# A change to a kernel

A Trainium2 kernel in raw Bass. Each change is traced through the code before it is run; then its result is given, and at the end why.

## The inputs

From the reference program:

~~~python
kernel_name = 'mk_gnn_resnorm_d4_gnn_r16_0a25a1'
~~~

The reference program's inputs, by name, type and shape:

~~~text
x: float32 [3125, 256]
src: int32 [53125]
dst: int32 [53125]
edge_type_3: int32 [53125]
edge_type_8: int32 [53125]
edge_weight: float32 [53125]
node_type_4: int32 [3125]
L0_gnn_W: float32 [256, 256]
L0_gnn_M: float32 [256, 256]
L1_gnn_W0: float32 [256, 256]
L1_gnn_al0: float32 [4, 64]
L1_gnn_ar0: float32 [4, 64]
L1_gnn_b0: float32 [256]
L1_gnn_W1: float32 [256, 256]
L1_gnn_al1: float32 [4, 64]
L1_gnn_ar1: float32 [4, 64]
L1_gnn_b1: float32 [256]
L2_gnn_W_Q: float32 [3, 4, 8, 32, 32]
L2_gnn_W_K: float32 [3, 4, 8, 32, 32]
L2_gnn_W_V: float32 [3, 4, 8, 32, 32]
L2_gnn_W_E: float32 [3, 3, 8, 32, 32]
L2_gnn_mu: float32 [3, 8, 3]
L2_gnn_Wo: float32 [3, 256, 256]
L2_gnn_bo: float32 [3, 256]
L2_gnn_ln1_g: float32 [3, 256]
L2_gnn_ln1_b: float32 [3, 256]
L2_gnn_ln2_g: float32 [3, 256]
L2_gnn_ln2_b: float32 [3, 256]
L2_gnn_w1: float32 [3, 256, 1024]
L2_gnn_b1: float32 [3, 1024]
L2_gnn_w2: float32 [3, 1024, 256]
L2_gnn_b2: float32 [3, 256]
L2_gnn_out_g: float32 [256]
L2_gnn_out_b: float32 [256]
L3_gnn_weight: float32 [8, 8192]
~~~

## The kernel

This version passes the check below. Parts that the changes do not touch are left out, as marked.

~~~python
from contextlib import ExitStack, contextmanager
import numpy as np
import concourse.bass as bass
from concourse import mybir
F32 = mybir.dt.float32
BF16 = mybir.dt.bfloat16
I32 = mybir.dt.int32
ALU = mybir.AluOpType
ACT = mybir.ActivationFunctionType
AX = mybir.AxisListType
P = 128
N = 3125
D = 256
E = 53125
T = -(-N // P)
# ... lines 16 to 18 left out
EP, EJ = 128, 416
RG, RP = 4, 104
SORT_J = 16
NSORT = EJ // SORT_J
EXTRA = EP * EJ - E
LASTCOL = EP - EXTRA
PAIRS = (E + 255 * T) // 256
# ... lines 26 to 43 left out
class Link:
    def __init__(self, eng, sem, idle=None):
        self.idle = idle
        self.eng, self.sem, self.base, self.n, self.i, self.per = eng, sem, 0, 0, None, 0
    def do(self, ins):
        ins.then_inc(self.sem, 1)
        self.n += 1
        return self.n
    def wait(self, at=None):
        v = self.base + (self.n if at is None else at)
        self.eng.wait_ge(self.sem, v if self.i is None else self.i * self.per + v)
    def step(self, ins):
        self.do(ins)
        self.wait()
    def alone(self):
        self.eng.sem_inc(self.idle, 1)
    @contextmanager
    def loop(self, count, per):
        self.base, self.n = self.base + self.n, 0
# ... lines 63 to 68 left out
def build(nc, io):
# ... lines 70 to 80 left out
    def keep(name, shape, dt=F32):
        return outer.enter_context(nc.sbuf_tensor(name, shape, dt))
    iota_row = keep("iota_row", [P, P])
    ident = keep("ident", [P, P])
# ... lines 85 to 87 left out
    X = keep("X", [P, T + 1, D])
# ... lines 89 to 91 left out
    tile_q = keep("tile_q", [1, PAIRS + 2], I32)
# ... lines 93 to 96 left out
    def stage():
        with nc.cleanup_on_exit():
            with ExitStack() as st:
                class S:
                    def sb(self, name, shape, dt=F32):
                        return st.enter_context(nc.sbuf_tensor(nc.make_name(name, True), shape, dt))
                    def ps(self, name, shape, dt=F32):
                        return st.enter_context(nc.psum_tensor(nc.make_name(name, True), shape, dt))
                    def sem(self, name):
                        return nc.alloc_semaphore(nc.make_name(name, True))
                yield S()
        nc.all_engine_barrier()
# ... lines 109 to 114 left out
    def bc(ap, axis, n):
        v = ap.unsqueeze(axis)
        shape = list(v.shape)
        shape[axis] = n
        return v.to_broadcast(shape)
    with stage() as s:
        s_c, s_z, s_i = s.sem("c"), s.sem("z"), s.sem("i")
        io_i = s.sb("io_i", [P, P], I32)
        io_p = s.sb("io_p", [P, 1], I32)
        with nc.Block() as blk:
            @blk.gpsimd
            def _(e):
                nc.gpsimd.iota(io_i[:, :], pattern=[[1, P]], base=0, channel_multiplier=0).then_inc(s_i, 1)
                nc.gpsimd.iota(io_p[:, :], pattern=[[0, 1]], base=0, channel_multiplier=1).then_inc(s_i, 1)
                nc.gpsimd.memset(ident[:, :], 0.0).then_inc(s_z, 1)
                e.wait_ge(s_z, 1)
                nc.gpsimd.affine_select(out=ident[:, :], in_=ident[:, :], compare_op=ALU.not_equal, fill=1.0,
                                        base=0, pattern=[[-1, P]], channel_multiplier=1).then_inc(s_c, 1)
            @blk.vector
            def _(e):
                nc.vector.memset(eps_c[:, :], EPS)
                nc.vector.memset(tile_q[:, PAIRS:], 0)
                nc.vector.memset(lo_s[:, CH:], -1.0)
                nc.vector.memset(X[:, T - 1:, :], 0.0)
                e.wait_ge(s_i, 2)
                nc.vector.tensor_copy(part_c[:, :], io_p[:, :])
                nc.vector.tensor_copy(iota_row[:, :], io_i[:, :])
                e.wait_ge(s_c, 1)
                nc.vector.tensor_copy(ident_b[:, :], ident[:, :])
    with ExitStack() as sorting:
        def skeep(name, shape, dt=F32):
            return sorting.enter_context(nc.sbuf_tensor(name, shape, dt))
# ... lines 147 to 149 left out
        with stage() as s:
# ... lines 151 to 155 left out
            s_in, s_p, s_r, s_v, s_t, s_pad, s_fill, s_d = (s.sem(n) for n in ("in", "p", "r", "v", "t", "pad", "fill", "d"))
            most, whole = (RG - 1) * RP * EP, (EJ - 1) * EP
            with nc.Block() as blk:
                @blk.scalar
                def _(e):
                    e.wait_ge(s_fill, 2)
                    for to, name in ((rows_i[:, 2, :], "edge_type_3"), (rows_i[:, 3, :], "edge_type_8"), (rows[:, F_W, :], "edge_weight")):
                        e.dma_start(to[:, 0:(RG - 1) * EP].rearrange("p (g e) -> p g e", g=RG - 1),
                                    io[name][0:most].rearrange("(g p e) -> p g e", g=RG - 1, p=RP)).then_inc(s_in, 16)
                        e.dma_start(to[0:RP - 1, (RG - 1) * EP:RG * EP],
                                    io[name][most:whole].rearrange("(p e) -> p e", p=RP - 1)).then_inc(s_in, 16)
                        e.dma_start(to[RP - 1:RP, (RG - 1) * EP:(RG - 1) * EP + LASTCOL],
                                    io[name][whole:E].unsqueeze(0)).then_inc(s_in, 16)
                    e.wait_ge(s_in, 240)
                    e.dma_start(X[:, 0:T - 1, :], io["x"][0:(T - 1) * P, :].rearrange("(t p) d -> p t d", p=P)
                                ).then_inc(s_d, 16)
                    e.dma_start(X[0:TAIL, T - 1, :], io["x"][(T - 1) * P:N, :]).then_inc(s_d, 16)
                    e.wait_ge(s_d, 32)
                @blk.sync
                def _(e):
                    def load(to, name):
                        e.dma_start(to[:, 0:(RG - 1) * EP].rearrange("p (g e) -> p g e", g=RG - 1),
                                    io[name][0:most].rearrange("(g p e) -> p g e", g=RG - 1, p=RP)).then_inc(s_in, 16)
                        e.dma_start(to[0:RP - 1, (RG - 1) * EP:RG * EP],
                                    io[name][most:whole].rearrange("(p e) -> p e", p=RP - 1)).then_inc(s_in, 16)
                        e.dma_start(to[RP - 1:RP, (RG - 1) * EP:(RG - 1) * EP + LASTCOL],
                                    io[name][whole:E].unsqueeze(0)).then_inc(s_in, 16)
                    e.wait_ge(s_fill, 2)
                    load(rows_i[:, 0, :], "src")
                    load(rows_i[:, 1, :], "dst")
                    e.wait_ge(s_p, 2)
                    e.dma_start(rec[0:CH * P, :].rearrange("(p c) f -> p (c f)", p=P), pad[:, :]).then_inc(s_pad, 16)
                    e.wait_ge(s_pad, 16)
                @blk.vector
                def _(e):
                    L = Link(e, s_v)
# ... lines 192 to 202 left out
                    L.do(nc.vector.tensor_scalar(tmp_i[:, 1, :], rows_i[:, 1, :], 7, None, ALU.logical_shift_right))
                    L.wait()
                    L.do(nc.vector.tensor_copy(rows[:, F_LO, :], tmp_i[:, 0, :]))
                    L.do(nc.vector.tensor_copy(rows[:, 6, :], tmp_i[:, 1, :]))
                    for k, f in ((2, F_I3), (3, F_I8)):
                        L.do(nc.vector.scalar_tensor_tensor(rows[:, f, :], rows_i[:, k, :], float(NP),
                                                            rows[:, F_SRC, :], ALU.mult, ALU.add))
                    L.wait()
                    e.sem_inc(s_r, 1)
                    for f in range(7):
                        e.wait_ge(s_t, f + 1)
                        o = hi_c[:, :] if f == 6 else R[:, :, f]
                        L.do(nc.vector.tensor_copy(o, ptr[f][:, 0:EJ]))
                    L.wait()
                    L.step(nc.vector.tensor_tensor(oh_hi[:, :, :], bc(iota_row[0:EP, 0:T], 1, EJ), bc(hi_c[:, :], 2, T),
                                                   ALU.is_equal))
                @blk.tensor
                def _(e):
                    e.wait_ge(s_r, 1)
                    for f in range(7):
                        for g in range(RG):
# ... lines 224 to 232 stand in the diff
            s_o, s_m, s_e = (s.sem(n) for n in ("o", "m", "e"))
            with nc.Block() as blk:
                @blk.vector
                def _(e):
                    e.sem_inc(s_m, 2)
                    def step(u, par, i):
                        e.wait_ge(s_m, u + 1)
                        nc.vector.tensor_tensor(oh[:, par, :, :], bc(iota_row[0:EP, :], 1, SORT_J),
                                                bc(R[:, bass.ds(u * SORT_J, SORT_J), F_LO], 2, P), ALU.is_equal
                                                ).then_inc(s_o, 1)
                    steps(e, NSORT, step)
                @blk.tensor
                def _(e):
                    def step(u, par, i):
                        e.wait_ge(s_o, u + 1)
                        e.wait_ge(s_e, u + 1)
                        for k in range(SORT_J):
                            last = nc.tensor.matmul(pc[par][:, k * T:(k + 1) * T], oh[:, par, k, :],
                                                    oh_hi[:, bass.ds(u * SORT_J + k, 1), :].rearrange("p a t -> p (a t)"),
                                                    start=True, stop=True)
                        last.then_inc(s_m, 1)
                    steps(e, NSORT, step)
                @blk.scalar
                def _(e):
# ... lines 257 to 263 stand in the diff
            tot = s.sb("tot", [P, T])
            base = s.sb("base", [P, T])
            pairs_i = s.sb("pairs_i", [P, T], I32)
            pairs = s.sb("pairs", [P, T])
# ... lines 268 to 320 stand in the diff
            oht = s.sb("oht", [P, SORT_J, P])
            tri = s.sb("tri", [EP, EP])
            eq = s.sb("eq", [EP, SORT_J, EP], BF16)
            dcol = s.sb("dcol", [EP, SORT_J])
            same = s.sb("same", [EP, SORT_J])
            sel = s.sb("sel", [EP, SORT_J, T])
            spos = s.sb("spos", [EP, SORT_J])
            slot = s.sb("slot", [EP, EJ], I32)
            beyond = s.sb("beyond", [EP, 1])
            W = s.sb("W", [P, 2, 2, D])
            xT = s.sb("xT", [P, 2, D])
            ys = s.sb("ys", [P, 2, D])
            beyond_h = s.sb("beyond_h", [P, D])
            ty_i = s.sb("ty_i", [T, P], I32)
            ty_r = s.sb("ty_r", [T, P])
            pt = [s.ps(f"pt{k}", [P, 8, P], BF16) for k in range(2)]
            pl = s.ps("pl", [EP, 512])
            px = s.ps("px", [P, 512])
            py = s.ps("py", [P, 512])
            pw = s.ps("pw", [P, 512])
            pty = s.ps("pty", [P, 512])
            s_tri, s_o, s_t, s_a, s_l, s_v, s_f, s_r, s_go, s_out = (
                s.sem(n) for n in ("tri", "o", "t", "a", "l", "v", "f", "r", "go", "out"))
            s_w, s_xt, s_xe, s_py, s_pw, s_ey, s_ew, s_ti, s_tz, s_tr, s_tt, s_ab = (
                s.sem(n) for n in ("w", "xt", "xe", "py", "pw", "ey", "ew", "ti", "tz", "tr", "tt", "ab"))
            s_d = [s.sem("d0"), s.sem("d1")]
            s_yo = [s.sem("yo0"), s.sem("yo1")]
            with nc.Block() as blk:
                @blk.sync
                def _(e):
                    def load(u):
                        if u >= 2:
                            e.wait_ge(s_f, u - 1)
                        n = SORT_J * EP if u < NSORT - 1 else SORT_J * EP - EXTRA
                        e.dma_start(drow[:, u % 2, :, :].rearrange("p j e -> p (j e)")[:, 0:n],
                                    io["dst"][u * SORT_J * EP:u * SORT_J * EP + n].unsqueeze(0)
# ... lines 357 to 376 left out
                def _(e):
                    def products(t):
                        if t == 0:
                            e.wait_ge(s_w, 32)
                        e.wait_ge(s_xe, t + 1)
                        for a, (bank, done, free) in enumerate(((pw, s_pw, s_ew), (py, s_py, s_ey))):
                            if t:
                                e.wait_ge(free, t)
                            for h in range(2):
                                last = nc.tensor.matmul(bank[:, 0:D], xT[:, t % 2, h * P:(h + 1) * P], W[:, a, h, :],
                                                        start=(h == 0), stop=(h == 1))
                            last.then_inc(done, 1)
                    for u in range(NSORT):
                        e.wait_ge(s_o, u + 1)
# ... lines 391 to 397 stand in the diff
                            e.wait_ge(s_xe, u)
                        for h in range(2):
# ... lines 400 to 406 stand in the diff
                                                    pref[:, :, u * SORT_J + k:u * SORT_J + k + 1].rearrange("p t a -> p (t a)"),
                                                    start=True, stop=True)
                        last.then_inc(s_l, 1)
                        if u:
                            products(u - 1)
                    products(NSORT - 1)
                @blk.scalar
                def _(e):
                    def rows(t):
                        e.wait_ge(s_pw, t + 1)
                        nc.scalar.copy(H[:, t, :] if t < T else beyond_h[:, :], pw[:, 0:D]).then_inc(s_ew, 1)
# ... lines 418 to 420 left out
                        nc.scalar.copy(ys[:, t % 2, :], py[:, 0:D]).then_inc(s_ey, 1)
                    for u in range(NSORT):
                        for k in range(SORT_J):
                            last = nc.scalar.activation(ab[:, k, :], iota_row[0:EP, :], ACT.Abs, scale=-1.0,
                                                        bias=R[:, u * SORT_J + k, F_LO:F_LO + 1])
                        last.then_inc(s_ab, 1)
                        e.wait_ge(s_ab, u + 1)
                        if u:
                            e.wait_ge(s_t, u)
                        nc.scalar.activation(oh[:, :, :], ab[:, :, :], ACT.Relu, scale=-1.0, bias=1.0).then_inc(s_o, 1)
                        e.wait_ge(s_t, u + 1)
                        for k in range(2):
                            last = nc.scalar.copy(oht[:, 8 * k:8 * k + 8, 0:EP], pt[k][:, :, 0:EP])
                        last.then_inc(s_a, 1)
                        e.wait_ge(s_xt, u + 1)
                        nc.scalar.copy(xT[:, u % 2, :], px[:, 0:D]).then_inc(s_xe, 1)
                        if u:
                            rows(u - 1)
                    rows(NSORT - 1)
                @blk.vector
# ... lines 441 to 451 stand in the diff
                        if u == 3:
                            e.wait_ge(s_tt, 1)
                            for t in range(NT):
                                L.do(nc.vector.tensor_scalar(masks[:, :, t], pty[:, 0:T], float(t), None, ALU.is_equal))
                        if last:
                            L.step(nc.vector.memset(drow[:, u % 2, SORT_J - 1, LASTCOL:EP], -1))
                        e.wait_ge(s_d[u % 2], u // 2 * 16 + 16)
                        for k in range(SORT_J):
                            L.do(nc.vector.scalar_tensor_tensor(eq[:, k, :], drow[:, u % 2, k, :], dcol[:, k:k + 1], tri[:, :],
                                                                ALU.is_equal, ALU.mult, accum_out=same[:, k:k + 1]))
                        e.wait_ge(s_l, u + 1)
                        L.step(nc.vector.tensor_tensor(sel[:, :, :], pl[:, 0:SORT_J * T].rearrange("p (j t) -> p j t", t=T),
                                                       oh_hi[:, j0:j0 + SORT_J, :], ALU.mult))
                        L.step(nc.vector.tensor_reduce(spos[:, :], sel[:, :, :], AX.X, ALU.add))
                        e.sem_inc(s_f, 1)
                        if last:
                            L.step(nc.vector.tensor_tensor(spos[:, SORT_J - 1:SORT_J], spos[:, SORT_J - 1:SORT_J], beyond[:, :],
                                                           ALU.add))
                        nc.vector.tensor_tensor(slot[:, j0:j0 + SORT_J], spos[:, :], same[:, :], ALU.add).then_inc(s_r, 1)
# ... lines 471 to 476 stand in the diff
                                            pattern=[[-1, EP]], channel_multiplier=1).then_inc(s_tri, 1)
                    nc.gpsimd.memset(beyond[:, :], 0.0).then_inc(s_tri, 1)
                    e.wait_ge(s_tri, 3)
                    nc.gpsimd.affine_select(out=beyond[:, :], in_=beyond[:, :], compare_op=ALU.is_gt, fill=float(CH * P),
                                            base=LASTCOL, pattern=[[0, 1]], channel_multiplier=-1).then_inc(s_tri, 1)
                    for u in range(NSORT):
                        e.wait_ge(s_r, u + 1)
                        e.sem_inc(s_go, 1)
                        for j in range(u * SORT_J, (u + 1) * SORT_J):
                            nc.gpsimd.indirect_dma_start(
                                out=rec, out_offset=bass.IndirectOffsetOnAxis(ap=slot[:, j:j + 1], axis=0),
                                in_=R[:, j, :], in_offset=None).then_inc(s_out, 16)
                    e.wait_ge(s_out, 16 * EJ)
# ... lines 490 to 496 left out
    def tiles_of(e_type, u):
        _, vals = nc.values_load_multi_w_load_instructions(
            tile_q[0:1, bass.ds(u * (BODY // 2), BODY // 2)], engines=[e_type], min_val=0, max_val=T - 1,
# ... lines 500 to 504 left out
    ORDER_V_SUMS = order("W0 t W1 A0 A1 W2 A2 A3 W3 B L A4 A5 A6 D1 A7 D2 D3")
    ORDER_T_DOTS = order("l G0 G1 Q2 G2 G3 Q3 G4 G5 N0 G6 C1 G7 N1 C2 C3 C4")
    ORDER_T_SUMS = order("l G0 G1 N0 G2 G3 N1 G4 C1 G5 G6 N2 G7 N3 C2 C3 C4")
    def attend(Qs, heads, row, at_k, idx, table, scratch, plus=None):
# ... lines 509 to 513 left out
        with stage() as s:
# ... lines 515 to 528 left out
            if plus is not None:
                bb = s.sb("bb", [P, D])
                s_bb = s.sem("bb")
# ... lines 532 to 536 left out
            (s_go, s_oh, s_ev, s_q, s_mul, s_red, s_T1, s_G, s_Gm, s_eg, s_sub, s_exp, s_T4, s_T5, s_fac, s_ex, s_m, s_pp,
             s_acc, s_d, s_ma, s_ab, s_ac) = (s.sem(n) for n in (
                 "go", "oh", "ev", "q", "mul", "red", "T1", "G", "Gm", "eg", "sub", "exp", "T4", "T5", "fac", "ex", "m", "pp",
                 "acc", "d", "ma", "ab", "ac"))
            s_g = [[s.sem(f"g{b}{q}") for q in range(NQ)] for b in range(RW)]
            s_lo = [s.sem(f"lo{k}") for k in range(LOB)]
            with nc.Block() as blk:
                @blk.sync
                def _(e):
                    if plus is not None:
                        e.dma_start(bb[:, :], plus[1].unsqueeze(0).to_broadcast([P, D])).then_inc(s_bb, 16)
                    for k in range(2 * NW):
                        if k >= LOB:
                            e.wait_ge(s_q, 2 * (k - LOB + 1))
                        e.dma_start(oht[:, k % LOB, :], lo_row[:, k * NHALF:(k + 1) * NHALF].to_broadcast([P, NHALF])
                                    ).then_inc(s_lo[k % LOB], 16)
                @blk.gpsimd
                def _(e):
                    for w in range(NW):
                        for q in range(NQ):
                            if w >= RW:
                                e.wait_ge(s_pp, (w + 2 - RW) * NPR + (2 * q + 2))
                                e.sem_inc(s_go, 1)
                            for c in range(4 * q, 4 * q + 4):
                                nc.gpsimd.indirect_dma_start(
                                    out=ring[:, w % RW, c, :], out_offset=None, in_=table,
                                    in_offset=bass.IndirectOffsetOnAxis(ap=idx[:, w * WC + c:w * WC + c + 1], axis=0)
                                    ).then_inc(s_g[w % RW][q], 16)
                @blk.tensor
                def _(e):
                    e.sem_inc(s_pp, 2 * NPR)
# ... lines 568 to 588 left out
                    def T1(w):
                        e.wait_ge(s_red, ((w + 1) * NQ + 2) if dots else w + 3)
                        nc.tensor.transpose(sc_t, scw[:, w % 2, :, :].rearrange("p h c -> p (h c)"), ident[:, :]).then_inc(s_T1, 1)
# ... lines 592 to 595 left out
                    def T4(w):
                        e.wait_ge(s_exp, w + 1)
                        nc.tensor.transpose(sc_t, S1, ident[:, :]).then_inc(s_T4, 1)
                        e.wait_ge(s_eg, w + 1)
                        nc.tensor.transpose(ex_t, S1, ident[:, :]).then_inc(s_T5, 1)
# ... lines 601 to 607 left out
                    def agg(w, p):
# ... lines 609 to 612 left out
                        e.wait_ge(s_m, w * NQ + p // 2 + 1)
# ... lines 614 to 637 left out
                def _(e):
# ... lines 639 to 656 left out
                    for w in range(NW):
# ... lines 658 to 668 left out
                        nc.scalar.copy(ring[:, w % RW, :, D:W8], ex_t.rearrange("p (h c) -> p c h", h=HD)).then_inc(s_ex, 1)
                @blk.vector
                def _(e):
                    C, M = Link(e, s_d), Link(e, s_ma)
                    e.sem_inc(s_mul, 2)
                    e.sem_inc(s_red, 2)
                    e.sem_inc(s_acc, 2)
                    C.do(nc.vector.memset(inF[:, :, :], -BIG))
                    C.do(nc.vector.memset(inR[:, :, :], -BIG))
                    C.wait()
# ... lines 679 to 682 left out
                    def dot(w, q):
# ... lines 684 to 686 left out
                        nc.vector.tensor_tensor(prod[:, q % 2, :, :], ring[:, w % RW, 4 * q:4 * q + 4, at_k:at_k + D],
                                                pq[q % 2][:, :].rearrange("p (c d) -> p c d", c=4), ALU.mult).then_inc(s_mul, 1)
                    def red(w, q):
                        e.wait_ge(s_mul, w * NQ + q + 3)
                        nc.vector.tensor_reduce(scw[:, w % 2, :, 4 * q:4 * q + 4].rearrange("p h c -> p c h"),
                                                prod[:, q % 2, :, :].rearrange("p c (h x) -> p c h x", h=HD),
                                                AX.X, ALU.add).then_inc(s_red, 1)
                    def leaky(w):
# ... lines 695 to 701 left out
                        nc.vector.scalar_tensor_tensor(sc, sc, 0.2, sc, ALU.mult, ALU.max).then_inc(s_red, 1)
# ... lines 703 to 712 left out
                    def D2(w):
                        C.wait()
                        C.do(nc.vector.transpose(at_c(inF, 2), two(FR[:, P - 1:P + 31])))
                        C.do(nc.vector.transpose(at_c(inR, 2), two(FR[:, P:P + 32])))
                        C.wait(3)
                        C.do(nc.vector.tensor_tensor_scan(flat(outF[:, :, :]), link[:, w, :], flat(inF[:, :, :]), -BIG,
                                                          ALU.add, ALU.max))
                        C.wait(4)
                        C.do(nc.vector.tensor_tensor_scan(flat(outR[:, :, :])[:, ::-1], link[:, w, :][:, ::-1],
                                                          flat(inR[:, :, :])[:, ::-1], -BIG, ALU.add, ALU.max))
                        C.wait(5)
                        C.do(nc.vector.transpose(two(colF[:, :]), at_c(outF, 1)))
                        C.wait(6)
                        C.do(nc.vector.transpose(two(colR[:, :]), at_c(outR, 3)))
                        C.do(nc.vector.tensor_copy(inF[:, :, 0], outF[:, :, 2 * WC]))
                        C.wait(7)
                        C.do(nc.vector.tensor_tensor_scan(F, pen[:, w, 0:P], sc_t, colF[:, 0:1], ALU.add, ALU.max))
                        C.do(nc.vector.tensor_tensor(dg[:, :], outF[:, :, 1], outR[:, :, 2], ALU.subtract))
                    def D3(w):
                        C.wait(10)
                        C.do(nc.vector.tensor_tensor_scan(R[:, ::-1], pen[:, w, 1:P + 1][:, ::-1], F[:, ::-1], colR[:, 0:1],
                                                          ALU.add, ALU.max))
                        C.wait(11)
                        nc.vector.scalar_tensor_tensor(G[:, :, :], bc(dg[:, :], 1, HD // 2), 0.0, mine[:, :, :], ALU.min, ALU.mult
                                                       ).then_inc(s_G, 1)
                        C.wait(12)
# ... lines 739 to 749 left out
                    def weigh(w, q):
# ... lines 751 to 754 left out
                        nc.vector.tensor_tensor(v, v, bc(ex, 3, D // heads), ALU.mult).then_inc(s_m, 1)
                    def add(w, tl, p):
                        if p == 0:
                            M.wait()
# ... lines 759 to 798 left out
    def sum_edges(idx, table, w_s=None, sort=False):
        with stage() as s:
# ... lines 801 to 804 left out
            s_oh, s_p, s_v, s_ab, s_rl, s_go = (s.sem(n) for n in ("oh", "p", "v", "ab", "rl", "go"))
            if sort:
# ... lines 807 to 818 left out
                s_in, s_t, s_w, s_x, s_gr, s_y, s_r, s_l, s_b, s_lo, s_src, s_los, s_h, s_ld = (s.sem(n) for n in (
# ... lines 820 to 824 left out
            s_g = [[s.sem(f"g{b}{k}") for k in range(BP)] for b in range(RB)]
# ... lines 826 to 831 left out
            with nc.Block() as blk:
# ... lines 833 to 850 left out
                def _(e):
                    if sort:
                        e.wait_ge(s_src, 1)
                    for p in range(PAIRS):
                        b, k = p // BP % RB, p % BP
                        if p >= RB * BP:
                            e.wait_ge(s_p, p + 1)
                            e.sem_inc(s_go, 1)
                        for c in range(2):
                            nc.gpsimd.indirect_dma_start(
                                out=ring[:, b, k, c, :], out_offset=None, in_=table,
                                in_offset=bass.IndirectOffsetOnAxis(ap=idx[:, 2 * p + c:2 * p + c + 1], axis=0)
                                ).then_inc(s_g[b][k], 16)
                @blk.tensor
                def _(e):
                    if sort:
                        e.wait_ge(s_in, 32)
                        for k, f in enumerate((F_SRC, F_LO, F_I3, F_I8, F_W, F_DST)):
# ... lines 869 to 872 left out
                            last.then_inc(s_t, 1)
# ... lines 874 to 885 left out
                    e.sem_inc(s_p, RB * BP)
                    def step(u, b, i):
                        e.wait_ge(s_oh, u + 1)
                        for k in range(BP):
                            bank = pp[b % 2 * BP + k]
                            e.wait_ge(s_g[b][k], i * 32 + 32)
                            e.wait_ge(s_v, u * BP + (k + 1))
                            for c in range(2):
                                last = nc.tensor.matmul(bank[:, 0:D], oh[:, b, 2 * k + c, :],
                                                        ring[:, b, k, c, :], start=(c == 0), stop=(c == 1))
                            last.then_inc(s_p, 1)
                    bodies(e, NBODY, step)
                @blk.scalar
                def _(e):
                    if sort:
                        nc.scalar.copy(acc[:, :, 0:D], H[:, :, :]).then_inc(s_h, 1)
# ... lines 902 to 904 left out
                        nc.scalar.copy(lo_b[0:LN[-1], LG - 1, :], col[0:LN[-1], LG - 1, :]).then_inc(s_lo, 1)
# ... lines 906 to 925 left out
                def _(e):
                    if sort:
# ... lines 928 to 940 left out
                        e.wait_ge(s_t, 1)
                        nc.vector.tensor_copy(src_i[:, 0:CH], pp[0][:, 0:CH]).then_inc(s_src, 1)
                        e.wait_ge(s_t, 2)
                        nc.vector.tensor_copy(lo_s[:, 0:CH], pp[1][:, 0:CH]).then_inc(s_los, 1)
                        for k, o in ((2, idx3_i), (3, idx8_c), (4, w_c), (5, dstc)):
                            e.wait_ge(s_t, k + 1)
# ... lines 947 to 949 left out
                        L.wait()
                        e.sem_inc(s_y, 1)
                        L.step(nc.vector.tensor_copy(dsth[:, :, :, :], bc(dstc[:, :].rearrange("p (w c) -> p w c", c=WC), 2, HD)))
                        e.sem_inc(s_x, 1)
# ... lines 954 to 961 left out
                        L.wait()
# ... lines 963 to 966 left out
                        L.wait()
                        e.sem_inc(s_l, 1)
# ... lines 969 to 972 left out
                        L.wait()
                        e.wait_ge(s_h, 1)
                    e.sem_inc(s_v, 2 * BP)
                    def step(u, b, i):
                        tl = tiles_of(mybir.EngineType.DVE, u)
                        for k in range(BP):
                            e.wait_ge(s_p, u * BP + (k + 1 + RB * BP))
                            e.wait_ge(s_v, u * BP + (k + 2 * BP))
                            a = acc[:, bass.ds(tl[k], 1), 0:D].rearrange("p a d -> p (a d)")
                            nc.vector.tensor_tensor(a, a, pp[b % 2 * BP + k][:, 0:D], ALU.add).then_inc(s_v, 1)
                    bodies(e, NBODY, step)
                    e.wait_ge(s_v, PAIRS + 2 * BP)
# ... lines 985 to 988 left out
    def z_stage(first, name, Qs):
        src = X if first else H
        ok = lambda t: 0 <= t < T
        with stage() as s:
# ... lines 993 to 998 left out
            s_o = [s.sem(f"o{k}") for k in range(3)]
# ... lines 1000 to 1008 left out
            (s_w, s_ww, s_v, s_va, s_sq, s_rs, s_x, s_t, s_xe, s_m, s_z, s_er, s_y, s_z0, s_ez) = (s.sem(n) for n in (
                "w", "ww", "v", "va", "sq", "rs", "x", "t", "xe", "m", "z", "er", "y", "z0", "ez"))
            with nc.Block() as blk:
                @blk.sync
                def _(e):
                    e.dma_start(W[:, :, 0:D], io["L1_gnn_W" + name].rearrange("(h p) m -> p h m", p=P)).then_inc(s_w, 16)
                    for j, a in enumerate(("al", "ar")):
                        e.dma_start(ab[:, j, :], io["L1_gnn_" + a + name].rearrange("h d -> (h d)").unsqueeze(0).to_broadcast([P, D])
                                    ).then_inc(s_w, 16)
                    for t in range(T):
                        e.wait_ge(s_z, t + 1)
                        e.dma_start(tab_z[t * P:(t + 1) * P, :], zs[:, t % 3, :]).then_inc(s_o[t % 3], 16)
                    for k in range(3):
                        e.wait_ge(s_o[k], 16 * len(range(k, T, 3)))
                @blk.gpsimd
                def _(e):
                    for t in range(T):
                        e.wait_ge(s_va if first else s_y, t + 1)
                        nc.gpsimd.memset(acc[:, t, :], 0.0)
                @blk.tensor
                def _(e):
                    for u in range(T + 1):
                        if ok(u):
# ... lines 1032 to 1036 left out
                            last.then_inc(s_t, 1)
                        t = u - 1
                        if ok(t):
# ... lines 1040 to 1047 left out
                            last.then_inc(s_m, 1)
                @blk.scalar
                def _(e):
                    for u in range(-1, T + 4):
# ... lines 1052 to 1061 left out
                        if ok(t):
                            e.wait_ge(s_t, t + 1)
                            if t >= 2:
                                e.wait_ge(s_m, t - 1)
                            nc.scalar.copy(xT[:, t % 2, :], px[t % 2][:, 0:D]).then_inc(s_xe, 1)
                        t = u - 3
                        if ok(t):
                            e.wait_ge(s_m, t + 1)
                            if t >= 3:
                                e.wait_ge(s_o[t % 3], 16 * (t // 3))
                            nc.scalar.copy(zs[:, t % 3, :], po[t % 2][:, 0:W8]).then_inc(s_z, 1)
                            nc.scalar.copy(er[:, t, :], po[t % 2][:, W8:WZ]).then_inc(s_er, 1)
                @blk.vector
                def _(e):
# ... lines 1076 to 1079 left out
                    for u in range(-1, T + 2):
                        if first:
# ... lines 1082 to 1086 left out
                            if ok(t):
# ... lines 1088 to 1091 left out
                                nc.vector.tensor_scalar(X[:, t, :], X[:, t, :], mv[:, t, 0:1], rs[:, t:t + 1],
                                                        ALU.subtract, ALU.mult).then_inc(s_x, 1)
# ... lines 1094 to 1106 left out
                        if u == 1:
# ... lines 1108 to 1113 left out
                            e.sem_inc(s_ww, 1)
# ... lines 1115 to 1132 left out
    def dense_stage(l, nxt, Qs=None, idx8_i=None, w_s=None):
        front, end = l is not None, nxt is None
        with stage() as s:
# ... lines 1136 to 1138 left out
            s_v, s_xm, s_f, s_xt, s_gm, s_kv, s_q, s_h, s_z = (s.sem(n) for n in (
                "v", "xm", "f", "xt", "gm", "kv", "q", "h", "z"))
            s_sq = s.sem("sq")
            if front:
# ... lines 1143 to 1159 left out
                (s_wo, s_gb, s_w1, s_w2, s_n, s_ta, s_xa, s_b, s_hb, s_pb, s_va, s_rc, s_l1, s_r1, s_tc, s_xc, s_d, s_ge, s_e,
                 s_pe) = (s.sem(n) for n in ("wo", "gb", "w1", "w2", "n", "ta", "xa", "b", "hb", "pb", "va", "rc", "l1", "r1",
                                             "tc", "xc", "d", "ge", "e", "pe"))
            else:
# ... lines 1164 to 1168 left out
                s_kx, s_y, s_z0, s_ez, s_va = (s.sem(n) for n in ("kx", "y", "z0", "ez", "va"))
            if not end:
# ... lines 1171 to 1180 left out
                s_wp, s_wq, s_mu, s_t, s_e2, s_m2, s_wt = (s.sem(n) for n in ("wp", "wq", "mu", "t", "e2", "m2", "wt"))
                s_o = [s.sem("o0"), s.sem("o1")]
                pt, po = tail[0], tail[1:4]
            else:
# ... lines 1185 to 1188 left out
                s_kx, s_w3, s_x, s_x3, s_y, s_fx, s_xx, s_g3, s_cd, s_ca = (
                    s.sem(n) for n in ("kx", "w3", "x", "x3", "y", "fx", "xx", "g3", "cd", "ca"))
                s_ho = [s.sem(f"ho{k}") for k in range(NHS)]
                pt, p3 = tail[0], tail[1:4]
# ... lines 1193 to 1202 left out
            with nc.Block() as blk:
                @blk.sync
                def _(e):
# ... lines 1206 to 1231 left out
                    else:
                        e.dma_start(X[:, 0:T, :].rearrange("p t d -> p (t d)"), keep_x).then_inc(s_kx, 16)
# ... lines 1234 to 1240 left out
                    for t in range(T):
# ... lines 1242 to 1244 left out
                        if not end:
# ... lines 1246 to 1248 left out
                            e.dma_start(o[:, :, 0:D], bc(w[:, 0, :], 1, NE)).then_inc(s_o[t % 2], 16)
# ... lines 1250 to 1264 left out
                def _(e):
# ... lines 1266 to 1268 left out
                    for u in steps_:
# ... lines 1270 to 1289 left out
                        if not end and ok(t):
# ... lines 1291 to 1293 left out
                            nc.gpsimd.tensor_tensor(
                                xm[:, t % 2, :, :, :], bc(H[:, t, :].rearrange("p (h x) -> p h x", h=HD), 2, NT),
                                bc(bc(masks[:, t, :], 1, HD), 3, HW), ALU.mult).then_inc(s_xm, 1)
                @blk.tensor
                def _(e):
# ... lines 1299 to 1307 left out
                    def B(t):
# ... lines 1309 to 1390 left out
                    for u in steps_:
                        if not end and u == 2:
                            e.wait_ge(s_wp, 16 * (NT + NE))
                            for h in range(HD):
                                last = nc.tensor.transpose(tail[h // 4][0:HW, (h % 4) * P:(h % 4 + 1) * P], WK[:, h, :], ident[:, :])
                                if h % 4 == 3:
                                    last.then_inc(s_t, 1)
# ... lines 1398 to 1436 left out
                def _(e):
                    def EA(t):
# ... lines 1439 to 1441 left out
                        nc.scalar.copy(xa[:, t % 2, :], pac[:, 0:D]).then_inc(s_xa, 1)
# ... lines 1443 to 1458 left out
                    def EC(t):
# ... lines 1460 to 1462 left out
                        nc.scalar.copy(xc[:, t % 2, :], pac[:, 0:D]).then_inc(s_xc, 1)
                    def EF(t, k):
# ... lines 1465 to 1467 left out
                        nc.scalar.copy(xT[:, t % 2, 4 * k:4 * k + 4, :].rearrange("p h n -> p (h n)"), pt[:, :]).then_inc(s_xt, 1)
# ... lines 1469 to 1476 left out
                    def EX(t):
# ... lines 1478 to 1480 left out
                        nc.scalar.copy(xx[:, t % 2, :], pt[:, 0:D]).then_inc(s_xx, 1)
# ... lines 1482 to 1488 left out
                    for u in steps_:
# ... lines 1490 to 1499 left out
                        if not end and u == 2:
                            for k in range(2):
                                e.wait_ge(s_t, k + 1)
# ... lines 1503 to 1530 left out
                def _(e):
                    L = Link(e, s_v)
                    def N(t):
                        nc.vector.tensor_tensor(acc[:, t, 0:D].rearrange("p (h x) -> p h x", h=HD),
                                                acc[:, t, 0:D].rearrange("p (h x) -> p h x", h=HD),
                                                bc(r[:, t, :], 2, HW), ALU.mult).then_inc(s_n, 1)
# ... lines 1537 to 1557 left out
                    for u in steps_:
# ... lines 1559 to 1561 left out
                        if not end and u == 4:
                            for k in range(2):
                                e.wait_ge(s_m2, k + 1)
                                nc.vector.tensor_tensor(
# ... lines 1566 to 1568 left out
                                    bc(mus[:, 4 * k:4 * k + 4, :], 3, HW), ALU.mult).then_inc(s_wt, 1)
                        if front:
# ... lines 1571 to 1592 left out
                            if k1 > k0:
                                L.wait()
# ... lines 1595 to 1670 left out
    def gnn3():
# ... lines 1672 to 1676 left out
        with stage() as s:
# ... lines 1678 to 1680 left out
            s_v, s_va, s_sq, s_rs, s_x, s_y, s_o = (s.sem(n) for n in ("v", "va", "sq", "rs", "x", "y", "o"))
# ... lines 1682 to 1685 left out
                def _(e):
                    for g in range(NG):
                        if g < NG - 1:
                            e.wait_ge(s_x, KT * g + KT)
                            e.dma_start(out[g * KT * P:(g + 1) * KT * P, :].rearrange("(t p) d -> p t d", p=P),
                                        X[:, g * KT:(g + 1) * KT, :]).then_inc(s_o, 16)
                        else:
                            e.wait_ge(s_x, T - OWN)
                            e.dma_start(out[g * KT * P:(T - OWN) * P, :].rearrange("(t p) d -> p t d", p=P),
                                        X[:, g * KT:T - OWN, :]).then_inc(s_o, 16)
                            e.wait_ge(s_y, OWN)
                            e.dma_start(out[(T - OWN) * P:(T - 1) * P, :].rearrange("(t p) d -> p t d", p=P),
                                        X[:, T - OWN:T - 1, :]).then_inc(s_o, 16)
                            e.dma_start(out[(T - 1) * P:N, :], X[0:TAIL, T - 1, :]).then_inc(s_o, 16)
                    e.wait_ge(s_o, 16 * (NG + 2))
                @blk.scalar
                def _(e):
                    def root(g):
                        e.wait_ge(s_va, KT * g + KT)
                        nc.scalar.activation(rs[:, g * KT:(g + 1) * KT], mv[:, g * KT:(g + 1) * KT, 1], ACT.Sqrt, bias=eps_c[:, :]
                                             ).then_inc(s_sq, 1)
                    def apply(g):
                        e.wait_ge(s_rs, 2 * g + 2)
                        for t in range(g * KT, min((g + 1) * KT, T - OWN)):
                            nc.scalar.activation(X[:, t, :], acc[:, t, 0:D], ACT.Identity, scale=rs[:, t:t + 1], bias=nb[:, t:t + 1]
                                                 ).then_inc(s_x, 1)
                    for g in range(NG):
                        root(g)
                        if g:
                            apply(g - 1)
                    apply(NG - 1)
# ... lines 1717 to 1763 left out
~~~

## The check

Each version is built for the chip and then run in the instruction-level simulator with its race detector on. The run must end, and the outputs must be finite and agree with the reference within bounds. A version can fail by a data race, a semaphore race, a deadlock, NaN or inf, wrong values, a read of memory that it has not written, or a refusal by the build. The simulator fills memory that was never written with NaN and refuses most reads of bytes that still belong to an earlier tile. The race detector takes semaphore waits and drains, with what follows from them, as order. Queue order serves between TensorE's matmuls and transposes, except in the row-tile case below; on another engine it does not order a compute instruction's write after an earlier compute instruction's read, whatever the distance. It also counts as data races, when nothing orders them, two engines on one PSUM bank and 32-partition quadrant, reads included; two matmuls from different row tiles of one tiling mode into one bank and quadrant; and two Pool instructions in which different Q7 cores both read or both write the same 16 partitions, the cores being counted from each operand's start partition. A wait on an engine's compute instruction covers its earlier compute instructions. Most reads of SBUF or PSUM bytes last written under another tensor's name are refused, padding included.

## Change 1, to the kernel above

~~~diff
--- before.py
+++ after.py
@@ -224,9 +224,7 @@
                             last = nc.tensor.transpose(ptr[f][:, g * RP:(g + 1) * RP],
                                                        rows[:, f, g * EP:(g + 1) * EP], ident[0:RP, 0:RP])
                         last.then_inc(s_t, 1)
-        pref = skeep("pref", [P, T, EJ])
-        counting = ExitStack()
-        cnt = counting.enter_context(nc.sbuf_tensor("cnt", [P, T, EJ], F32))
+        pref = skeep("pref", [P, T, EJ + 1])
         with stage() as s:
             oh = s.sb("oh", [EP, 2, SORT_J, P], BF16)
             pc = [s.ps(f"pc{k}", [P, 512]) for k in range(2)]
@@ -257,7 +255,7 @@
                     e.sem_inc(s_e, 2)
                     def step(u, par, i):
                         e.wait_ge(s_m, u + 3)
-                        nc.scalar.copy(cnt[:, :, bass.ds(u * SORT_J, SORT_J)],
+                        nc.scalar.copy(pref[:, :, bass.ds(u * SORT_J + 1, SORT_J)],
                                        pc[par][:, 0:SORT_J * T].rearrange("p (j t) -> p t j", t=T)).then_inc(s_e, 1)
                     steps(e, NSORT, step)
         with stage() as s:
@@ -268,53 +266,11 @@
             pend = s.sb("pend", [P, T + 1])
             upper = s.sb("upper", [P, P])
             ones = s.sb("ones", [P, P])
-            q_i = s.sb("q_i", [1, PAIRS], I32)
-            q_f = s.sb("q_f", [1, PAIRS])
-            q_ge = pref[0:1, :, :].rearrange("p t j -> p (t j)")[:, 0:PAIRS * T].rearrange("p (q t) -> p q t", t=T)
-            pt = s.ps("pt", [P, 512])
-            s_v, s_u, s_t, s_m = (s.sem(n) for n in ("v", "u", "t", "m"))
-            with nc.Block() as blk:
-                @blk.gpsimd
-                def _(e):
-                    nc.gpsimd.memset(upper[:, :], 1.0).then_inc(s_u, 1)
-                    nc.gpsimd.memset(ones[:, :], 1.0).then_inc(s_u, 1)
-                    nc.gpsimd.iota(q_i[:, :], pattern=[[1, PAIRS]], base=0, channel_multiplier=0).then_inc(s_u, 1)
-                    e.wait_ge(s_u, 3)
-                    nc.gpsimd.affine_select(out=upper[:, :], in_=upper[:, :], compare_op=ALU.is_gt, fill=0.0,
-                                            base=0, pattern=[[1, P]], channel_multiplier=-1).then_inc(s_u, 1)
-                @blk.tensor
-                def _(e):
-                    e.wait_ge(s_u, 4)
-                    e.wait_ge(s_t, 1)
-                    nc.tensor.matmul(pt[:, 0:T], upper[:, :], tot[:, :], start=True, stop=True)
-                    nc.tensor.matmul(pt[:, T:2 * T], ones[:, :], tot[:, :], start=True, stop=True).then_inc(s_m, 1)
-                @blk.vector
-                def _(e):
-                    L = Link(e, s_v)
-                    nc.vector.tensor_reduce(tot[:, :], cnt[:, :, :], AX.X, ALU.add).then_inc(s_t, 1)
-                    e.wait_ge(s_m, 1)
-                    L.step(nc.vector.tensor_scalar(pairs_i[:, :], pt[:, T:2 * T], 255.0, None, ALU.add))
-                    L.step(nc.vector.tensor_scalar(pairs_i[:, :], pairs_i[:, :], 8, None, ALU.logical_shift_right))
-                    L.do(nc.vector.tensor_copy(pairs[:, :], pairs_i[:, :]))
-                    L.do(nc.vector.memset(base[:, :], 0.0))
-                    L.do(nc.vector.memset(pend[:, :], 0.0))
-                    L.wait()
-                    L.step(nc.vector.tensor_tensor_scan(pend[:, 1:T + 1], base[:, :], pairs[:, :], 0.0, ALU.add, ALU.add))
-                    L.do(nc.vector.scalar_tensor_tensor(base[:, :], pend[:, 0:T], 256.0, pt[:, 0:T], ALU.mult, ALU.add))
-                    e.wait_ge(s_u, 4)
-                    L.do(nc.vector.tensor_copy(q_f[:, :], q_i[:, :]))
-                    L.wait()
-                    L.step(nc.vector.tensor_tensor(q_ge, bc(q_f[:, :], 2, T), bc(pend[0:1, 1:T + 1], 1, PAIRS), ALU.is_ge))
-                    L.step(nc.vector.tensor_reduce(q_f[:, :], q_ge, AX.X, ALU.add))
-                    L.do(nc.vector.tensor_scalar(tile_q[:, 0:PAIRS], q_f[:, :], float(T - 1), None, ALU.min))
-                    L.wait()
-                    L.step(nc.vector.tensor_copy(pref[:, :, 0], base[:, :]))
-                    for t in range(T):
-                        L.do(nc.vector.tensor_tensor_scan(pref[:, t, 1:EJ], cnt[:, t, 0:EJ - 1], cnt[:, t, 0:EJ - 1],
-                                                          base[:, t:t + 1], ALU.add, ALU.max))
-                    L.wait()
-        counting.close()
-        with stage() as s:
+            q_i = s.sb("q_i", [T, PAIRS], I32)
+            q_f = s.sb("q_f", [T, PAIRS])
+            own = s.sb("own", [T, T])
+            ends = s.sb("ends", [T, 1])
+            s_vp, s_up, s_tp, s_mp, s_pr, s_qt, s_qm = (s.sem(n) for n in ("vp", "up", "tp", "mp", "pr", "qt", "qm"))
             drow = s.sb("drow", [EP, 2, SORT_J, EP], I32)
             ab = s.sb("ab", [EP, SORT_J, P], BF16)
             oh = s.sb("oh", [EP, SORT_J, P], BF16)
@@ -391,7 +347,16 @@
                         for k in range(SORT_J):
                             last = nc.tensor.transpose(pt[k // 8][:, k % 8, 0:EP], oh[:, k, :], ident_b[0:EP, 0:EP])
                         last.then_inc(s_t, 1)
+                        if u == 0:
+                            e.wait_ge(s_up, 4)
+                            e.wait_ge(s_tp, 1)
+                            nc.tensor.matmul(pty[:, 0:T], upper[:, :], tot[:, :], start=True, stop=True)
+                            nc.tensor.matmul(pty[:, T:2 * T], ones[:, :], tot[:, :], start=True, stop=True).then_inc(s_mp, 1)
+                        if u == 1:
+                            e.wait_ge(s_qt, 1)
+                            nc.tensor.matmul(pty[0:1, 0:PAIRS], ones[0:T, 0:1], q_f[:, :], start=True, stop=True).then_inc(s_qm, 1)
                         if u == 2:
+                            e.wait_ge(s_qt, 2)
                             e.wait_ge(s_tr, 1)
                             nc.tensor.transpose(pty[:, 0:T], ty_r[:, :], ident[0:T, 0:T]).then_inc(s_tt, 1)
                         if u:
@@ -400,7 +365,9 @@
                             last = nc.tensor.transpose(px[:, h * P:(h + 1) * P], X[:, u, h * P:(h + 1) * P], ident[:, :])
                         last.then_inc(s_xt, 1)
                         e.wait_ge(s_a, u + 1)
-                        if u:
+                        if u == 0:
+                            e.wait_ge(s_pr, 1)
+                        else:
                             e.wait_ge(s_f, u)
                         for k in range(SORT_J):
                             last = nc.tensor.matmul(pl[:, k * T:(k + 1) * T], oht[:, k, 0:EP],
@@ -441,11 +408,36 @@
                 def _(e):
                     L = Link(e, s_v)
                     nc.vector.memset(ty_i[:, :], 0).then_inc(s_tz, 1)
+                    B = Link(e, s_vp)
+                    nc.vector.tensor_reduce(tot[:, :], pref[:, :, 1:EJ + 1], AX.X, ALU.add).then_inc(s_tp, 1)
+                    B.do(nc.vector.memset(base[:, :], 0.0))
+                    B.do(nc.vector.memset(pend[:, :], 0.0))
+                    e.wait_ge(s_mp, 1)
+                    B.step(nc.vector.tensor_scalar(pairs_i[:, :], pty[:, T:2 * T], 255.0, None, ALU.add))
+                    B.step(nc.vector.tensor_scalar(pairs_i[:, :], pairs_i[:, :], 8, None, ALU.logical_shift_right))
+                    B.step(nc.vector.tensor_copy(pairs[:, :], pairs_i[:, :]))
+                    B.step(nc.vector.tensor_tensor_scan(pend[:, 1:T + 1], base[:, :], pairs[:, :], 0.0, ALU.add, ALU.add))
+                    B.step(nc.vector.scalar_tensor_tensor(base[:, :], pend[:, 0:T], 256.0, pty[:, 0:T], ALU.mult, ALU.add))
+                    for t in range(T):
+                        B.do(nc.vector.tensor_tensor_scan(pref[:, t, 1:EJ], pref[:, t, 1:EJ], pref[:, t, 1:EJ],
+                                                          base[:, t:t + 1], ALU.add, ALU.max))
+                    B.do(nc.vector.tensor_copy(pref[:, :, 0], base[:, :]))
+                    B.wait()
+                    e.sem_inc(s_pr, 1)
                     e.wait_ge(s_tri, 4)
                     for u in range(NSORT):
                         j0 = u * SORT_J
                         last = u == NSORT - 1
                         L.step(nc.vector.tensor_copy(dcol[:, :], R[:, j0:j0 + SORT_J, F_DST]))
+                        if u == 0:
+                            e.wait_ge(s_up, 4)
+                            B.do(nc.vector.tensor_tensor(own[:, :], pend[0:T, 1:T + 1], ident[0:T, 0:T], ALU.mult))
+                            B.step(nc.vector.tensor_copy(q_f[:, :], q_i[:, :]))
+                            B.step(nc.vector.tensor_reduce(ends[:, :], own[:, :], AX.X, ALU.add))
+                            nc.vector.tensor_scalar(q_f[:, :], q_f[:, :], ends[:, 0:1], None, ALU.is_ge).then_inc(s_qt, 1)
+                        if u == 2:
+                            e.wait_ge(s_qm, 1)
+                            nc.vector.tensor_scalar(tile_q[:, 0:PAIRS], pty[0:1, 0:PAIRS], float(T - 1), None, ALU.min).then_inc(s_qt, 1)
                         if u == 1:
                             e.wait_ge(s_ti, 32)
                             nc.vector.tensor_copy(ty_r[:, :], ty_i[:, :]).then_inc(s_tr, 1)
@@ -471,6 +463,12 @@
                     e.wait_ge(s_r, NSORT)
                 @blk.gpsimd
                 def _(e):
+                    nc.gpsimd.memset(upper[:, :], 1.0).then_inc(s_up, 1)
+                    nc.gpsimd.memset(ones[:, :], 1.0).then_inc(s_up, 1)
+                    nc.gpsimd.iota(q_i[:, :], pattern=[[1, PAIRS]], base=0, channel_multiplier=0).then_inc(s_up, 1)
+                    e.wait_ge(s_up, 3)
+                    nc.gpsimd.affine_select(out=upper[:, :], in_=upper[:, :], compare_op=ALU.is_gt, fill=0.0,
+                                            base=0, pattern=[[1, P]], channel_multiplier=-1).then_inc(s_up, 1)
                     nc.gpsimd.memset(tri[:, :], 1.0).then_inc(s_tri, 1)
                     e.wait_ge(s_tri, 1)
                     nc.gpsimd.affine_select(out=tri[:, :], in_=tri[:, :], compare_op=ALU.is_gt, fill=0.0, base=0,
~~~

### Trace

1. The hunks, in order.
 - Hunk 1: `pref` grows to `[P, T, EJ + 1]`; `cnt` and its ExitStack go.
 - Hunk 2: the counting stage's ScalarE copy writes `pref` at `u * SORT_J + 1` instead of `cnt`.
 - Hunk 3: the separate prefix stage goes; its buffers join the sorting stage. `q_i` and `q_f` become `[T, PAIRS]`; `own` and `ends` are new, as are seven semaphores. PSUM bank `pt` is replaced by use of `pty`.
 - Hunk 4: TensorE gains two matmuls into `pty` at u=0, one at u=1, and a wait on `s_qt` 2 at u=2.
 - Hunk 5: TensorE waits on `s_pr` at u=0 before the `pl` matmuls.
 - Hunk 6: VectorE gains the prefix work before its loop, the `own`/`ends`/`q_f` work at u=0, and `tile_q` at u=2.
 - Hunk 7: GpSimd builds `upper`, `ones` and `q_i` first.

2. Constants: T = 25, EJ = 416, NSORT = 26, PAIRS = (53125 + 6375) // 256 = 232. Count write: u=0 covers columns 1..16, u=13 covers 209..224, u=25 covers 401..416. The row has 417 columns, so the last slice ends exactly at the end. Column 0 is unwritten for now. `tensor_reduce(tot, pref[:, :, 1:EJ + 1])` reads 1..416, all written by ScalarE under the name `pref`, with the stage barrier between. No NaN enters there.

3. Do the scans give the old prefix? Before, output column j (1..415) took `cnt` column j-1 with `base` as the initial value. Now count j-1 lies in column j, and `pref[:, t, 1:EJ]` is scanned in place. With nonnegative counts and base, `(x + state) max x` equals x + state. Column 1 becomes base + cnt0 and column 415 becomes base plus counts 0..414. Column 0 is copied from `base`. `pl` uses `u * SORT_J + k`, at most 415, so column 416 with its raw count is never used there. Values agree.

4. Is the in-place scan a hazard? Source and destination are the same addresses, not a shifted overlap, and a scan consumes each element before producing it. The Trainium skill's page on VectorE warns of two-port modes for partial overlap with a single source; this operation has two tensor inputs and exact overlap. The earlier read of `pref` by the reduce is another matter, because VectorE queue order does not order a write after a read. The chain is: the reduce increments `s_tp`; TensorE does `wait_ge(s_tp, 1)` and then increments `s_mp`; VectorE does `wait_ge(s_mp, 1)` before any scan. That orders it.

5. The `s_vp` counts. The memsets of `base` and `pend` make 1 and 2. `pairs_i` is 3 and its step waits for 3, covering both memsets. The shift is 4, `pairs` 5, the `pend` scan 6, and `base` 7, each waited on. The scan reads zeros in `base` before `base` is rewritten, with the wait at 6 between. The 25 scans reach 32, the column-0 copy 33, `B.wait()` waits for 33, and only then is `s_pr` raised. The scans touch disjoint rows, and the copy touches column 0 only. TensorE at u=0 waits for `s_pr` before reading `pref`. Closed.

6. GpSimd: three increments of `s_up`, a wait for 3, then the affine_select makes 4. TensorE and VectorE wait for 4, so `upper`, `ones` and `q_i` are complete. All operands start at partition 0, so each Q7 core keeps its own 16 partitions. None is in PSUM. `s_tri` still reaches 4 through its own four instructions.

7. Does the tile-number calculation hold? The `ones` matmul gives every partition the totals, so `pend` is equal on all partitions. `own = pend[0:T, 1:T+1] * ident[0:T, 0:T]` keeps the diagonal, and its reduction gives `ends[t] = pend[t+1]`. `q_f[t, q]` becomes q >= pend[t+1]. The matmul with `ones[0:T, 0:1]` contracts 25 partitions to `pty[0:1, 0:232]`, the same count as the old reduction over t. Then min with 24 goes to int32 `tile_q[:, 0:232]`. For q=0, with pend[1] > 0 the count is 0. The values are small integers, exact in fp32.

8. Order inside that work: `own` makes 34, the `q_f` copy makes 35 and its step waits for both. The `ends` reduction makes 36 and is waited on before the in-place compare reads the scalar, which the skill's warning about stale `[P, 1]` statistics asks for. The compare increments `s_qt` to 1. `ident` comes from an earlier stage; `pend` was completed at 6.

9. The bank `pty`. At u=0 two matmuls with `start=True` write columns 0..24 and 25..49. By the skill's PSUM page the second start clears bits, not data, and nothing accumulates, so the first result stands. VectorE reads both halves after `s_mp`, which the second matmul raises. May the u=1 matmul hit a read still running? Its wait for `s_qt` 1 follows `base` (waited at 7) on VectorE. The u=2 transpose waits for `s_qt` 2, raised by the `tile_q` read itself. The mask reads at u=3 wait for `s_tt`. All matmuls start at partition 0, so no second row tile appears. The 232 fp32 columns take 928 bytes, within one bank. No collision.

10. Can the waits form a cycle? At u=0 TensorE needs `s_o` 1 from ScalarE (independent of the prefix), `s_up` 4 and `s_tp` 1 (VectorE's first work). VectorE needs `s_mp`, which TensorE raises before `s_pr`. TensorE then sends `s_xt`, takes `s_a` 1, since ScalarE needs only `s_t` 1 for it, and takes `s_pr`. VectorE waits for `s_l` 1 only after raising `s_qt` 1. At u=1 TensorE has `s_qt` 1, then `s_f` 1 from the end of VectorE's u=0, and raises `s_l` 2. VectorE completes u=1, enters u=2, finds `s_qm` 1 already raised, and raises `s_qt` 2. TensorE at u=2 needs that, and VectorE needs nothing from TensorE's u=2 before it. At u=3 VectorE takes `s_tt`. No later trip uses the new semaphores. No cycle.

11. Is any new wait met by the wrong increment? `s_qt` has two increments, both on VectorE, and the second is behind `s_qm`, itself behind the wait for 1. `s_up` and `s_vp` each have one incrementing engine; `s_tp`, `s_mp`, `s_pr` and `s_qm` one increment each. Closed.

12. Space: the sorting stage gains 4×100 + 104 + 2×512 + 2×928 + 100 + 4 = 3488 bytes per partition, and `pref` 100 more. `cnt`, 41,600 bytes, leaves the earlier peak. Some allocations are left out, so the total cannot be formed. PSUM has pt0, pt1, pl, px, py, pw and pty, seven banks as before.

13. Weighing: no printed line leads to a failure. The riskiest new access is the in-place scan over `pref` after the reduce's read, closed by `e.wait_ge(s_mp, 1)`; next is the reuse of `pty`, closed by `e.wait_ge(s_qt, 2)`. What remains is unprinted SBUF allocation. The forecast is a pass.

Verdict before the run: it passes the check (chance of passing: 87 in 100).

### Result

The version passed the check. It also gave the right result on a Trainium2 chip.

## Why change 1 passed

A near version failed with a data race:

~~~text
RaceCondition: Single-core race (core 0)
READ(pref) without proper synchronization with prior op WRITE(pref) which is DVE instruction #89, but this READ is only synchronized with DVE instructions through #88.
Prior Instruction I-2852 : DVE TensorCopy out=[dt.float32@pref_set:[[10425, 128], [417, 25]]] in=[dt.float32@base_698_set:[[25, 128], [1, 25]]] 
Current Instruction I-905 :  PE Matmult wait:S[pr_712]>=1 out=[dt.float32@pl_735_set:[[512, 128], [1, 25]]] in=[dt.float32@pref_set:[[10425, 128], [417, 25]], dt.float32@oht_718_set:[[2048, 128], [1, 128]]] start_tensor_calc=True stop_tensor_calc=True tile_size=(128, 128) tile_position=(0, 0) 
~~~

From that version to this one:

~~~diff
--- before.py
+++ after.py
@@ -422,5 +422,5 @@
                         B.do(nc.vector.tensor_tensor_scan(pref[:, t, 1:EJ], pref[:, t, 1:EJ], pref[:, t, 1:EJ],
                                                           base[:, t:t + 1], ALU.add, ALU.max))
-                    nc.vector.tensor_copy(pref[:, :, 0], base[:, :])
+                    B.do(nc.vector.tensor_copy(pref[:, :, 0], base[:, :]))
                     B.wait()
                     e.sem_inc(s_pr, 1)
~~~

The easiest place to break is the handover of `pref` from VectorE to TensorE at u=0. Hunk 6 ends the prefix work with `B.do(nc.vector.tensor_copy(pref[:, :, 0], base[:, :]))`, `B.wait()`, `e.sem_inc(s_pr, 1)`; hunk 5 makes TensorE take `e.wait_ge(s_pr, 1)` before its `pl` matmuls, which read a column of `pref` per k.

`B.do` counts the copy on `s_vp`. Two memsets, five steps and 25 scans give 32 and the copy gives 33, so `B.wait()` waits for 33 and `s_pr` then stands for every write.

The near version issued the same copy without `B.do`. `B.n` stayed at 32, so `B.wait()` was satisfied by the last scan and `s_pr` could rise with the copy still in flight. The message names the pair: the PE Matmult waiting on `pr_712` reads `pref`, synchronized with DVE only through #88, while the TensorCopy from `base_698` is #89.

The deciding rule comes from the check: a wait on an engine's compute instruction covers that one and its earlier compute instructions, not a later one. The skill's PSUM page likewise says that a sequencer-side increment is no completion signal for an engine instruction still in flight.

Before the change, `L.step` waited on this copy, and the stage's closing barrier stood before the matmuls. The near version on a chip: not run.

The trace in hindsight. The forecast was right. Step 5 decided it: it counts "the column-0 copy 33" and has `B.wait()` cover it before `s_pr` is raised, which is exactly what the near version lacked. Recounted: 2 + 5 + 25 + 1 = 33, then 34, 35 and 36 for `own`, `q_f` and `ends`; 3488 bytes is also right. Step 13 ranked the in-place scan as riskiest, while the near run failed on the column-0 copy. Step 12 left the SBUF total open because allocations are left out; the passing build settles that it fits. The pass and the chip's right result also settle the in-place scan of step 4 for this shape.

To carry over. When a separate stage is merged into a consumer's stage and its closing barrier goes, check that every write to the shared buffer, the last one above all, is known complete when the ready signal is sent, as by a wait on a counter that it or a later compute instruction of its engine raises.
